# A change to a kernel

A Trainium2 kernel in raw Bass. Each change is traced through the code before it is run; then its result is given, and at the end why.

## The inputs

From the reference program:

~~~python
kernel_name = 'mk_gnn_preln_d2_gnn_r8_8cc54d'
~~~

The reference program's inputs, by name, type and shape:

~~~text
x: float32 [12500, 64]
src: int32 [212500]
dst: int32 [212500]
edge_attr_64: float32 [212500, 64]
L0_gnn_W1: float32 [64, 128]
L0_gnn_b1: float32 [128]
L0_gnn_W2: float32 [128, 64]
L0_gnn_b2: float32 [64]
L0_gnn_bn_gamma: float32 [64]
L0_gnn_bn_beta: float32 [64]
L1_gnn_W1: float32 [64, 64]
L1_gnn_b1: float32 [64]
L1_gnn_W2: float32 [64, 64]
L1_gnn_b2: float32 [64]
L1_gnn_ln_w: float32 [1]
L1_gnn_ln_b: float32 [1]
~~~

## The kernel

This version passes the check below. Parts that the changes do not touch are left out, as marked.

~~~python
from contextlib import ExitStack
import concourse.bass as bass
from concourse import mybir
ALU = mybir.AluOpType
ACT = mybir.ActivationFunctionType
F32 = mybir.dt.float32
I32 = mybir.dt.int32
F16 = mybir.dt.float16
BF16 = mybir.dt.bfloat16
FP8 = mybir.dt.float8e4
X = mybir.AxisListType.X
ds = bass.ds
P = 128
F = 64
FE = F + 1
HID = 128
PN = 125
W = 128
NT = 10
SUB = 5
NSUB = PN // SUB
XC = 3 * F + 2
AP_STEP = 4
NSLOT = 4
# ... lines 25 to 27 left out
NA = 4
NBANK = 4
TURN_GAP = 2.6
DENSE = (50, 67, 67)
# ... lines 32 to 37 left out
NCH = 4
def make_plan(k, D, built, groups, with_gather, at0):
# ... lines 40 to 42 left out
    pe, act, dve, sp, pool = [], [], [], [], []
    seq = []
    if k == 0:
        seq = [("built", w) for w in built]
    else:
        old = [w for w in range(D) if w not in built]
        n_b = 0
        for q in range(D):
            if n_b < len(built) and q >= 3 and (q - 2) * len(built) >= n_b * (D - 4):
                seq.append(("built", built[n_b]))
                n_b += 1
            else:
                seq.append(("loaded", old.pop(0)))
        assert not old and n_b == len(built)
    b = at0["b"]
    for q, (kind, w) in enumerate(seq):
        last = None
        if kind == "built":
# ... lines 61 to 92 left out
    for u, (due, kind, v) in enumerate(use):
        t = max(due, t + TURN_GAP)
        turn[kind, v] = u
        pe.append((t, "turn", u))
        dve.append((t + 2.1, "add", u))
    pe, act, dve, sp = ([(kind, v) for _, kind, v in sorted(e)] for e in (pe, act, dve, sp))
    gats = [n for n, g in enumerate(groups) if g in with_gather]
    return dict(D=D, seq=seq, built=built, groups=groups, gats=gats, gat_of={n: i for i, n in enumerate(gats)},
                use=[(kind, v) for _, kind, v in use], turn=turn, pe=pe, act=act, dve=dve, sp=sp, **at0)
def kernel_body(nc, x, src, dst, edge, W01, b01, W02, b02, gamma, beta,
                          W11, b11, W12, b12, ln_w, ln_b, out):
    N = x.shape[0]
    E = src.shape[0]
    J = N // PN
    G = E // (P * NT)
    R = (E - G * P * NT) // 2
    assert N == J * PN and 1 < R <= P and E == G * P * NT + 2 * R and PN == NSUB * SUB
    NG = G + 1
    JF = J * F
    JC = J // NCH
    assert J % NCH == 0 and J % 2 == 0 and J % AP_STEP == 0 and J // AP_STEP == NSUB
    D0, D1 = DENSE[0], DENSE[1]
    assert D1 == DENSE[2] and RED < D0 < D1
    QG = [(PN * d * (E // N) - MARGIN) // (P * NT) for d in DENSE]
    G0 = QG[0]
    KC = J * SUB
    NB0 = D0 * NSUB
    NBLD = (D0 + D1 - D0 + RED) * NSUB
    NC = (NBLD + P - 1) // P
    NROW = E // P
    NRB = (NROW + P - 1) // P
    SHIFT = RED * NSUB
    assert KC <= 512 and NROW * P <= E and NC * P <= 2048
    pe, act, dve, pool, sp = nc.tensor, nc.scalar, nc.vector, nc.gpsimd, nc.sync
    engines = [pe, act, dve, pool, sp]
    with ExitStack() as ctx:
        def sb(name, shape, dt=F32):
            return ctx.enter_context(nc.sbuf_tensor(name, shape, dt))
        def sem(name):
            return ctx.enter_context(nc.semaphore(name))
        tables = [nc.dram_tensor(f"table{k}", [N, 3 * F], BF16, kind="Internal").ap() for k in range(3)]
        deg_dram = nc.dram_tensor("deg_dram", [1, N], F32, kind="Internal").ap()
# ... lines 135 to 141 stand in the diff
        o_g = o_e + NEDGE * n_e
        o_S = o_g + NSLOT * NT * 3 * F // 2
        o_oh = o_S + NS * NT * W // 2
        n_oh = KC // 2
        o_ob = o_oh + NOH * n_oh
        n_ob = (PN + 1) // 2
        o_v = o_ob + NOH * n_ob
        o_q = o_v + 2 * F
        AR = o_q + 2 * FE
        acc = sb("acc", [P, N + W])
        arena = sb("arena", [P, AR])
        X1 = arena[:, 0:JF]
        C = arena[:, o_A:o_A + JF]
        H = arena[:, o_A + JF:o_A + 2 * JF]
        assert 2 * JF == NA * n_A and JF <= o_A and 2 * J <= AR - o_v
        mean = arena[:, o_v:o_v + J]
        var = arena[:, o_v + J:o_v + 2 * J]
        pst = arena[:, o_e:o_e + (J + 7) // 8 * F].rearrange("p (c f) -> p c f", f=F)
        srcT = sb("srcT", [P, NT, G - G0], I32)
# ... lines 161 to 163 left out
        iota1 = sb("iota1", [P, KC], F16)
        iota0 = sb("iota0", [P, W], F16)
        src_l = sb("src_l", [P, 2], I32)
        dst_l = sb("dst_l", [P, 2], I32)
        dstb_l = sb("dstb_l", [P, 1], I32)
        rel_l = sb("rel_l", [P, 5])
        relh_l = sb("relh_l", [P, 2], F16)
        base = sb("base", [1, NG], I32)
        iota = sb("iota", [P, W])
        rowid = sb("rowid", [P, 1], I32)
# ... lines 174 to 187 left out
        dis = sb("dis", [P, J])
        dis2 = sb("dis2", [P, J])
# ... lines 190 to 193 left out
        cnt = sb("cnt", [P, D1])
        run_i = sb("run_i", [P, NC], I32)
        run_f = sb("run_f", [P, 5, NC])
        first_f = sb("first_f", [P, NRB])
        run_first = sb("run_first", [P, NRB], I32)
        flag = sb("flag", [1, 1], I32)
        bad = sb("bad", [1, 2])
        g_src = sb("g_src", [P, NT], I32)
        g_dst = sb("g_dst", [P, NT], I32)
        g_cur = sb("g_cur", [P, NT])
        psum = ctx.enter_context(nc.psum_tensor("psum", [P, 8, 512], F32))
        ps_b = [psum[:, i, 0:KC] for i in range(NBANK)]
        ps_v = [psum[:, i, 0:3 * F + 1] for i in (4, 7)]
        ps_q = psum[:, 5, 0:3 * FE]
        ps_g = psum[:, 6, 0:W]
# ... lines 209 to 212 left out
        Xs = arena[:, 0:o_A].bitcast(BF16).rearrange("p (j x) -> p j x", x=XC)
        Xp = [Xs[:, :, i * F:(i + 1) * F] for i in range(3)]
        def part(o, k, n):
            return arena[:, o + k * n:o + (k + 1) * n]
        def A(k):
            return part(o_A, k, n_A).bitcast(FP8).rearrange("p (j d) -> p j d", d=P)
        def oh(k):
            return part(o_oh, k, n_oh).bitcast(F16)
        def ob(k):
            return part(o_ob, k, n_ob).bitcast(F16)[:, 0:PN]
        def ebuf(k, i=0):
            return part(o_e + k * n_e, i, NT * FE)
        def e3(k):
            upper = part(o_e, k, n_e).bitcast(BF16)[:, 1:2 * n_e:2]
            return upper.rearrange("p (s t f) -> p t s f", s=3, t=NT)
        def gbuf(n):
            return part(o_g, n, NT * 3 * F // 2).bitcast(BF16).rearrange("p (t f) -> p t f", f=3 * F)
        def sbuf(n):
            return part(o_S, n, NT * W // 2).bitcast(BF16).rearrange("p (t w) -> p t w", w=W)
        def vbuf(k):
            return part(o_v, k, F)
        def qbuf(k):
            return part(o_q, k, FE)
        order0 = []
        for n in range(max(G0, NG - G0)):
            order0 += [g for g in (G0 + n, n) if (g < NG if g >= G0 else n < G0) and (g != n or n < G0)]
        assert sorted(order0) == list(range(NG))
        l_src, l_dst, l_small, l_w, l_first = sem("l_src"), sem("l_dst"), sem("l_small"), sem("l_w"), sem("l_first")
# ... lines 241 to 247 stand in the diff
        v_tile, v_bad, v_flag = (sem(n) for n in ("v_tile", "v_bad", "v_flag"))
        p_turn, v_turn = sem("p_turn"), sem("v_turn")
        v_seq = sem("v_seq")
        v_mean, k_cen, v_cen, a_sq, v_var, a_sd, v_nrm = (
            sem(n) for n in ("v_mean", "k_cen", "v_cen", "a_sq", "v_var", "a_sd", "v_nrm"))
        a_spl, v_spl = sem("a_spl"), sem("v_spl")
        p_loop, a_loop, v_loop = sem("p_loop"), sem("a_loop"), sem("v_loop")
        v_set, a_dsq = sem("v_set"), sem("a_dsq")
        v_oh, p_bld, a_ev, p_app, v_fold = (sem(n) for n in ("v_oh", "p_bld", "a_ev", "p_app", "v_fold"))
        v_S, v_rest1, v_rest2, p_q, v_fq, p_win, v_add = (
            sem(n) for n in ("v_S", "v_rest1", "v_rest2", "p_q", "v_fq", "p_win", "v_add"))
        d_gat = [sem(f"d_gat{i}") for i in range(NSLOT)]
        d_edg = [sem(f"d_edg{i}") for i in range(NEDGE)]
        d_cnt = [sem(f"d_cnt{i}") for i in range(NA)]
        st_cnt = [sem(f"st_cnt{i}") for i in range(NA)]
        v_pass = sem("v_pass")
        p_hid, a_hid, p_up, v_up, p_sum, v_part = (
            sem(n) for n in ("p_hid", "a_hid", "p_up", "v_up", "p_sum", "v_part"))
        v_dis, a_dis, v_bnc, a_bsq, v_bvar, a_bsd, v_x1, v_w12 = (
            sem(n) for n in ("v_dis", "a_dis", "v_bnc", "a_bsq", "v_bvar", "a_bsd", "v_x1", "v_w12"))
        p_node, v_node = sem("p_node"), sem("v_node")
        v_fm, a_fsq, v_fv, a_fsd, v_fb, a_fin, v_out = (
            sem(n) for n in ("v_fm", "a_fsq", "v_fv", "a_fsd", "v_fb", "a_fin", "v_out"))
        t_src, t_dst, t_edg, t_gat, t_gd, t_cur, t_S, t_mm, t_add, t_end, t_go = (
            sem(n) for n in ("t_src", "t_dst", "t_edg", "t_gat", "t_gd", "t_cur", "t_S", "t_mm", "t_add", "t_end",
                             "t_go"))
        tally = {"seq": 0, "sum": 0}
        def V(ins):
            tally["seq"] += 1
            ins.then_inc(v_seq, 1)
            dve.wait_ge(v_seq, tally["seq"])
        edge_g = edge[0:G * P * NT, :].rearrange("(g p t) f -> g p t f", p=P, t=NT)
        edge_r = edge[G * P * NT:E, :].rearrange("(p t) f -> p t f", t=2)
        src_g = src[0:G * P * NT].rearrange("(g p t) -> g p t", p=P, t=NT)
        dst_g = dst[0:G * P * NT].rearrange("(g p t) -> g p t", p=P, t=NT)
        src_r = src[G * P * NT:E].rearrange("(p t) -> p t", t=2)
        dst_r = dst[G * P * NT:E].rearrange("(p t) -> p t", t=2)
        dst_row = dst[0:NROW * P].rearrange("(t e) -> t e", e=P)
        blocks = [(b, min(P, G - b)) for b in range(0, G, P)]
        NB = len(blocks)
        EG = P * NT
        NE = NC * P
        o_run = 2 * NB * EG
        assert o_run + 3 * NE <= N + W and 2 * NE <= o_run
# ... lines 292 to 297 stand in the diff
        o_t = o_w + 2 * NB * EG
        rel_r, src_r1 = (part(o_t, i, NE) for i in range(2))
        iota_s = part(o_t + 2 * NE, 0, NE // 2).bitcast(F16)
        less = [part(o_t, i, NE // 2).bitcast(BF16) for i in range(2)]
        onesb = part(o_t, 2, NE // 2).bitcast(BF16)[:, 0:P]
        iota_si = part(o_t, 0, NE).bitcast(I32)
        assert o_t + 2 * NE + NE // 2 <= o_v
        def by_run(t):
            return t.rearrange("p (c e) -> p c e", e=P)
        def per_run(t):
            return t.rearrange("p (c a) -> p c a", a=1).broadcast_to([P, NC, P])
        N_RAW = NB * 16
        N_SMALL = 5 * 16
        N_W = 12 * 16
        xv = x.rearrange("(j p) f -> p j f", p=PN)
        x1v = x1_dram.rearrange("(p j) f -> p (j f)", p=PN)
        outv = out.rearrange("(j p) f -> p j f", p=PN)
        assert 4 * NB <= 10
        nt_b = min(NT, 512 // G)
        turns = [(t0, min(nt_b, NT - t0)) for t0 in range(0, NT, nt_b)]
# ... lines 318 to 327 stand in the diff
        chunk = [(c * JC, (c + 1) * JC) for c in range(NCH)]
        def sp_load():
            for b in range(NRB):
                r = min(P, NROW - b * P)
                sp.dma_start(run_first[0:r, b:b + 1], dst_row[b * P:b * P + r, 0:1],
                             allow_slow_non_contiguous=True).then_inc(l_first, 16)
            for k, a, s in ((1, src, l_src), (0, dst, l_dst)):
                for b, (g0, r) in enumerate(blocks):
                    sp.dma_start(raw(k, b, r).bitcast(I32),
                                 a[g0 * EG:(g0 + r) * EG].rearrange("(g e) -> g e", e=EG)).then_inc(s, 16)
            sp.dma_start(base[0:1, 0:G], dst[0:G * EG].rearrange("(g e) -> e g", e=EG)[0:1, :],
                         allow_slow_non_contiguous=True).then_inc(l_small, 16)
            last = dst[G * EG:G * EG + 1].rearrange("(a b) -> a b", a=1)
            sp.dma_start(base[0:1, G:NG], last).then_inc(l_small, 16)
            sp.dma_start(src_l[0:R, :], src_r).then_inc(l_small, 16)
            sp.dma_start(dst_l[0:R, :], dst_r).then_inc(l_small, 16)
            sp.dma_start(dstb_l[0:R, :], last.broadcast_to([R, 1])).then_inc(l_small, 16)
            for t, a in ((w01[:, :], W01), (w02[:, :], W02), (w11[0:F, :], W11), (w12[0:F, :], W12),
                         (w11[F:F + 1, :], b11.rearrange("(a b) -> a b", a=1)),
                         (w12b[F:F + 1, :], b12.rearrange("(a b) -> a b", a=1))):
                sp.dma_start(t, a).then_inc(l_w, 16)
            sp.dma_start(b01c[:, :], b01.rearrange("(a b) -> a b", b=1)).then_inc(l_w, 16)
            for i, a in enumerate((b02, gamma, beta)):
                sp.dma_start(rows[:, i, :], a.rearrange("(a b) -> a b", a=1).broadcast_to([P, F])).then_inc(l_w, 16)
            for i, a in enumerate((ln_w, ln_b)):
                sp.dma_start(lnwb[:, i:i + 1],
# ... lines 354 to 360 stand in the diff
            act.wait_ge(l_dst, N_RAW)
            for b, (g0, r) in enumerate(blocks):
                act.copy(relf[b], raw(0, b, r).bitcast(I32)).then_inc(a_raw, 1)
        def act_runs():
            act.wait_ge(d_run, 2 * NC * 16)
# ... lines 366 to 382 stand in the diff
            dve.memset(epst[:, :], EPS)
            V(dve.memset(mm[:, :], 0.0))
            dve.memset(ones[:, :], 1.0)
            dve.memset(onesb[:, :], 1.0)
            V(dve.tensor_scalar(ident[:, :], iota[:, 0:P], rowf[:, 0:1], None, ALU.is_equal))
            dve.tensor_copy(identb[:, :], ident[:, :])
            dve.tensor_scalar(idscale[:, :], ident[:, :], 1.0 / SCALE, None, ALU.mult).then_inc(v_ident, 1)
            dve.wait_ge(v_ident, 1)
            bound, late, limit = run_f[:, 0, :], run_f[:, 3, :], run_f[:, 2, :]
            V(dve.tensor_copy(bound, run_i[:, :]))
            V(dve.tensor_scalar(late, bound, float(NB0), None, ALU.is_ge))
            V(dve.scalar_tensor_tensor(out=bound, in0=late, scalar=-float(SHIFT), in1=bound,
# ... lines 395 to 408 left out
        def pe_first_rows():
            for b in range(NRB):
                pe.wait_ge(v_less, b + 1)
                for q in range(0, NE, 512):
                    m = min(512, NE - q)
# ... lines 414 to 416 left out
        def dve_rows():
            dve.wait_ge(p_less, NRB)
            got = ps_r.rearrange("p b n -> p (b n)")[:, 0:NE]
# ... lines 420 to 449 left out
        def dve_keys():
# ... lines 451 to 453 left out
            it = iota[:, :].rearrange("p (a e) -> p a e", a=1).broadcast_to([P, NC, P])
# ... lines 455 to 482 left out
        def dve_edge_lists():
# ... lines 484 to 497 left out
            V(dve.tensor_scalar(mm[:, 0:1], mm[:, 14:15], float(W - 1), None, ALU.is_gt))
# ... lines 499 to 525 left out
                for b0, m in keyrows:
                    pe.wait_ge(v_turn, n - 1)
                    for b in range(m):
                        t = pe.transpose(ps_t[n % 2][:, b * P:(b + 1) * P], mat[:, (b0 + b) * P:(b0 + b + 1) * P],
                                         ident[:, :])
                    t.then_inc(p_turn, 1)
                    n += 1
        def dve_turn_keys():
            n = 2 * NTU
            for tgt in (keyT, modT):
                for b0, m in keyrows:
                    dve.wait_ge(p_turn, n + 1)
                    dve.tensor_copy(tgt[:, b0 * P:(b0 + m) * P], ps_t[n % 2][:, 0:m * P]).then_inc(v_turn, 1)
# ... lines 539 to 547 stand in the diff
                if c % 2:
                    dve.wait_ge(v_mean, k * NCH + c + 1)
                    dve.tensor_tensor(v3(H, j0, j1), v3(X1, j0, j1), bc_f(mean, j0, j1),
                                      ALU.subtract).then_inc(v_cen, 1)
            for c, (j0, j1) in enumerate(chunk):
                dve.wait_ge(a_sq, k * NCH + c + 1)
                dve.tensor_reduce(var[0:PN, j0:j1], v3(C, j0, j1), X, ALU.add).then_inc(v_var, 1)
            for c, (j0, j1) in enumerate(chunk):
                dve.wait_ge(a_sd, k * NCH + c + 1)
                V(dve.reciprocal(var[0:PN, j0:j1], var[0:PN, j0:j1]))
                if k == 1:
                    V(dve.tensor_tensor(var[0:PN, j0:j1], var[0:PN, j0:j1], dis[0:PN, j0:j1], ALU.mult))
                dve.scalar_tensor_tensor(out=v3(H, j0, j1), in0=v3(H, j0, j1), scalar=0.0, in1=bc_f(var, j0, j1),
                                         op0=ALU.max, op1=ALU.mult).then_inc(v_nrm, 1)
        def pool_norm(k):
            for c, (j0, j1) in enumerate(chunk):
                if c % 2 == 0:
                    pool.wait_ge(v_mean, k * NCH + c + 1)
                    pool.tensor_tensor(v3(H, j0, j1), v3(X1, j0, j1), bc_f(mean, j0, j1),
                                       ALU.subtract).then_inc(k_cen, 1)
        def act_norm(k):
            for c, (j0, j1) in enumerate(chunk):
                if c % 2:
                    act.wait_ge(v_cen, k * (NCH // 2) + c // 2 + 1)
                else:
                    act.wait_ge(k_cen, k * (NCH // 2) + c // 2 + 1)
                act.activation(C[0:PN, j0 * F:j1 * F], H[0:PN, j0 * F:j1 * F], ACT.Square).then_inc(a_sq, 1)
            for c, (j0, j1) in enumerate(chunk):
                act.wait_ge(v_var, k * NCH + c + 1)
                act.activation(var[0:PN, j0:j1], var[0:PN, j0:j1], ACT.Sqrt, bias=epst[0:PN, 0:1],
                               scale=1.0 / F).then_inc(a_sd, 1)
        def act_split(k, i, c):
            j0, j1 = chunk[c]
            if i == 0:
                act.wait_ge(v_nrm, k * NCH + c + 1)
            else:
                act.wait_ge(v_spl, k * 2 * NCH + (i - 1) * NCH + c + 1)
            act.copy(Xp[i][0:PN, j0:j1, :], v3(H if i == 0 else C, j0, j1)).then_inc(a_spl, 1)
        def dve_split(k, i, c):
            j0, j1 = chunk[c]
            dve.wait_ge(a_spl, k * 3 * NCH + i * NCH + c + 1)
            if i < 2:
                dve.tensor_tensor(v3(C, j0, j1), v3(H if i == 0 else C, j0, j1), Xp[i][0:PN, j0:j1, :],
                                  ALU.subtract).then_inc(v_spl, 1)
# ... lines 592 to 601 stand in the diff
        def pe_self_loops(k):
            pe.wait_ge(v_nrm, (k + 1) * NCH)
            for c, j0, j1 in loops:
                if c >= 2 and c % 2:
                    pe.wait_ge(v_loop, (k - 1) * L_DVE + (c - 2) // 2 + 1)
                elif c >= 2:
                    pe.wait_ge(a_loop, (k - 1) * L_ACT + (c - 2) // 2 + 1)
                for j in range(j0, j1):
                    t = pe.transpose(ps_h[c % 2][0:F, (j - j0) * PN:(j - j0 + 1) * PN],
                                     H[0:PN, j * F:(j + 1) * F], ident[0:PN, 0:PN])
                t.then_inc(p_loop, 1)
        def loop_got(c, j0, j1):
            return ps_h[c % 2][0:F, 0:(j1 - j0) * PN].rearrange("f (j p) -> f j p", p=PN)
# ... lines 615 to 624 left out
        def dve_enter(k):
            if k == 0:
                for q in range(NEDGE):
                    V(dve.memset(ebuf(q).rearrange("p (t f) -> p t f", f=FE)[:, :, F:FE], 1.0))
                dve.wait_ge(k_zero, 1)
# ... lines 630 to 632 left out
            if k < 2:
                dve.memset(Xs[0:PN, :, 3 * F:3 * F + 1], 1.0).then_inc(v_set, 1)
        def pe_enter(k):
            pe.wait_ge(a_spl, (k + 1) * 3 * NCH)
# ... lines 637 to 640 left out
        def act_enter(k):
            if k == 1:
                act.activation(acc[F:F + 1, 0:N], acc[F:F + 1, 0:N], ACT.Sqrt,
# ... lines 644 to 646 left out
        def pool_enter(k):
            pool.wait_ge(st_tab, tab_done(k))
        def sp_enter(k):
            sp.wait_ge(a_spl, (k + 1) * 3 * NCH)
            if k > 0:
                sp.wait_ge(p_loop, k * len(loops))
                for i in range(NA):
# ... lines 654 to 656 left out
        for k in range(3):
            built = (range(D0), range(D0 - RED, D1), ())[k]
# ... lines 659 to 666 left out
        got_cnt, kept_before, kept, n_got, n_kept = {}, {}, [], [0] * NA, [0] * NA
        last_b = {}
        for k in range(3):
            pl = plans[k]
            for i, n in enumerate(pl["gats"]):
                slot = (pl["g0"] + i) % NSLOT
                count[slot] += 16 * shape(pl["groups"][n])[1]
                gat_sum[k, n] = count[slot]
            b = pl["b"]
            for q, (kind, w) in enumerate(pl["seq"]):
                slot = (pl["d0"] + q) % NA
                kept_before[k, q] = n_kept[slot]
                if kind == "built":
                    n_kept[slot] += 16
                    b += NSUB
                    last_b[k, q] = b
                else:
                    n_got[slot] += 16
                    got_cnt[k, q] = n_got[slot]
            kept.append(list(n_kept))
        def dve_pass(k):
            pl = plans[k]
            fe = FE if k == 0 else F
            for kind, v in pl["dve"]:
                if kind == "oh":
# ... lines 692 to 694 left out
                    dve.tensor_scalar(oh(v % NOH), iota1[:, :], keyT[:, v:v + 1], None,
                                      ALU.is_equal).then_inc(v_oh, 1)
                elif kind == "S":
# ... lines 698 to 701 left out
                    if g < G:
                        rel = relT[:, :, g:g + 1].broadcast_to([P, NT, W])
                        it = iota0[:, :].rearrange("p (a w) -> p a w", a=1).broadcast_to([P, NT, W])
                        dve.tensor_tensor(S, rel, it, ALU.is_equal).then_inc(v_S, 1)
                    else:
                        rel = relh_l[0:R, :].rearrange("p (t a) -> p t a", a=1).broadcast_to([R, 2, W])
                        it = iota0[0:R, :].rearrange("p (a w) -> p a w", a=1).broadcast_to([R, 2, W])
                        dve.tensor_tensor(S[0:R, 0:2, :], rel, it, ALU.is_equal).then_inc(v_S, 1)
                elif kind in ("rest1", "rest2"):
                    parts, nt = shape(pl["groups"][v])
                    e, i = v % NEDGE, 0 if kind == "rest1" else 1
# ... lines 713 to 720 left out
                elif kind == "fold_q":
# ... lines 722 to 727 left out
                elif kind == "fold_v":
# ... lines 729 to 737 left out
                elif kind == "add":
# ... lines 739 to 743 left out
                    if kind_u == "grp":
                        g = pl["groups"][n]
                        b = dve.value_load(base[0:1, g:g + 1], min_val=0, max_val=N - 1)
                        win, got = acc[0:fe, ds(b, W)], ps_g[0:fe, :]
                    else:
                        w = pl["seq"][n][1]
                        win, got = acc[0:F, w * PN:(w + 1) * PN], ps_g[0:F, 0:PN]
                    dve.tensor_tensor(win, win, got, ALU.add).then_inc(v_add, 1)
            dve.wait_ge(v_add, pl["u0"] + len(pl["use"]))
        def pe_pass(k):
# ... lines 754 to 756 left out
            for kind, v in pl["pe"]:
                if kind == "bld":
# ... lines 759 to 763 left out
                elif kind == "app":
                    q, i = v
                    n = pl["d0"] + q
                    slot = n % NA
                    if i == 0:
                        if pl["seq"][q][0] == "built":
                            pe.wait_ge(a_ev, last_b[k, q])
                        else:
                            pe.wait_ge(d_cnt[slot], got_cnt[k, q])
                        if n >= 2:
                            pe.wait_ge(v_fold, n - 1)
                    for j in range(i * AP_STEP, (i + 1) * AP_STEP):
                        last = pe.matmul(ps_v[n % 2][0:PN, 0:xc], A(slot)[0:PN, j, 0:PN], Xs[0:PN, j, 0:xc],
                                         start=(j == 0), stop=(j == J - 1))
                    if i == NSUB - 1:
                        last.then_inc(p_app, 1)
                elif kind == "grp":
# ... lines 781 to 792 left out
                    if gathered:
                        slot = (pl["g0"] + pl["gat_of"][v]) % NSLOT
                        pe.wait_ge(d_gat[slot], gat_sum[k, v])
                        to = ps_q.rearrange("p (s f) -> p s f", s=3)[:, :, 0:F]
                        for t in range(nt):
                            last = pe.matmul(to, S[0:parts, t, :],
                                             gbuf(slot)[0:parts, t, :].rearrange("p (s f) -> p s f", s=3),
                                             start=(k > 0 and t == 0), stop=(t == nt - 1))
                    last.then_inc(p_q, 1)
                elif kind == "turn":
# ... lines 803 to 815 left out
        def act_pass(k):
            pl = plans[k]
            for kind, (b, q, i) in pl["act"]:
                n = pl["d0"] + q
                slot = n % NA
                if i == 0:
                    if n >= NA:
                        act.wait_ge(p_app, n - NA + 1)
                    if kept_before[k, q]:
                        act.wait_ge(st_cnt[slot], kept_before[k, q])
                act.wait_ge(p_bld, b + 1)
                act.activation(A(slot)[0:PN, :, i * SUB:(i + 1) * SUB],
                               ps_b[b % NBANK][0:PN, :].rearrange("p (j r) -> p j r", r=SUB), ACT.Copy,
                               scale=SCALE, saturate=False).then_inc(a_ev, 1)
        def pool_gather(k, i):
# ... lines 831 to 833 left out
            slot = (pl["g0"] + i) % NSLOT
            for t in range(nt):
                idx = srcT[:, t, g - G0:g - G0 + 1] if g < G else src_l[0:R, t:t + 1]
                pool.indirect_dma_start(
                    out=gbuf(slot)[0:parts, t, :], out_offset=None, in_=tables[k],
                    in_offset=bass.IndirectOffsetOnAxis(ap=idx, axis=0)).then_inc(d_gat[slot], 16)
# ... lines 840 to 843 left out
                    pool.wait_ge(p_q, pl["f0"] + pl["gats"][i - NSLOT] + 1)
                pool_gather(k, i)
        def sp_pass(k):
            pl = plans[k]
            for kind, v in pl["sp"]:
                if kind == "edges":
                    g = pl["groups"][v]
                    parts, nt = shape(g)
                    if v >= NEDGE:
                        sp.wait_ge(p_q, v - NEDGE + 1)
                    to = ebuf(v % NEDGE).rearrange("p (t f) -> p t f", f=FE)
                    sp.dma_start(to[0:parts, 0:nt, 0:F], edge_g[g] if g < G else edge_r).then_inc(d_edg[v % NEDGE], 16)
# ... lines 856 to 862 stand in the diff
                    slot = n % NA
                    if v >= NA:
# ... lines 865 to 871 stand in the diff
            dve.wait_ge(v_fold, plans[k]["d0"] + DENSE[k])
            dve.tensor_reduce(mm[0:PN, 15:16], cnt[0:PN, 0:DENSE[k]], X, ALU.add).then_inc(v_chk, 1)
            dve.wait_ge(p_sum, SUM_CHECK[k])
            V(dve.tensor_scalar(bad[0:1, 1:2], ps_s[0:1, 0:1], SCALE * QG[k] * EG, None, ALU.is_equal))
            V(dve.tensor_scalar(bad[0:1, 1:2], bad[0:1, 1:2], -1.0, 1.0, ALU.mult, ALU.add))
            V(dve.tensor_tensor(bad[0:1, 0:1], bad[0:1, 0:1], bad[0:1, 1:2], ALU.max))
            dve.tensor_copy(flag[:, :], bad[0:1, 0:1]).then_inc(v_flag, 1)
        def pe_check(k):
            pe.wait_ge(v_chk, k + 1)
            pe.matmul(ps_s[0:1, 0:1], mm[0:PN, 15:16], ones[0:PN, 0:1], start=True, stop=True).then_inc(p_sum, 1)
        SUM_CHECK = (2, 5)
        SUM_BN = (3, 4)
        SUM_GN = (6, 7)
        def slow_begin(k):
            if k == 0:
                dve.memset(acc[:, :], 0.0).then_inc(t_cur, 1)
# ... lines 888 to 905 left out
        def slow_group(k, g, parts, nt):
# ... lines 907 to 922 left out
            for t in range(nt):
                pool.indirect_dma_start(
                    out=gb[0:parts, t, :], out_offset=None, in_=tables[k],
# ... lines 926 to 949 left out
            with nc.Fori(0, (N + W - 1) // W, 1, engines=[pe.engine, dve.engine]) as w:
                cur = g_cur[0:parts, 0:nt].rearrange("p (t a) -> p t a", a=1).broadcast_to([parts, nt, W])
                it = iota[0:parts, :].rearrange("p (a w) -> p a w", a=1).broadcast_to([parts, nt, W])
# ... lines 953 to 968 left out
                dve.tensor_scalar(g_cur[0:parts, 0:nt], g_cur[0:parts, 0:nt], float(W), None,
                                  ALU.subtract).then_inc(t_cur, 1)
                win = acc[0:rows_a, ds(w * W, W)]
                dve.tensor_tensor(win, win, ps_g[0:rows_a, 0:W], ALU.add).then_inc(t_add, 1)
# ... lines 973 to 1002 left out
        hbuf = [H[:, i * 500:(i + 1) * 500] for i in range(3)]
        hid = [(j, min(J, j + JH)) for j in range(0, J, JH)]
# ... lines 1005 to 1036 left out
        def dve_perceptron():
            dve.wait_ge(l_w, N_W)
            for c in range(NU):
                a = hid[2 * c][0]
                last = min(2 * c + 1, NH - 1)
                j1 = hid[last][1]
                dve.wait_ge(p_up, last + 1)
                dve.tensor_tensor(v3(C, a, j1), ps_t[c % 2][0:PN, 0:(j1 - a) * F].rearrange("p (j f) -> p j f", f=F),
                                  bc_row(rows[0:PN, 0, :], j1 - a), ALU.add).then_inc(v_up, 1)
                dve.wait_ge(v_up, c + 1)
                V(dve.tensor_reduce(pst[0:PN, c, :], C[0:PN, a * F:j1 * F].rearrange("p (j f) -> p f j", f=F), X,
                                    ALU.add))
        def sp_degrees():
# ... lines 1050 to 1064 stand in the diff
            V(dve.tensor_tensor(dis2[0:PN, :], dis[0:PN, :], dis[0:PN, :], ALU.mult))
        def act_degrees():
            act.wait_ge(v_dis, 1)
            act.activation(dis[0:PN, :], dis[0:PN, :], ACT.Sqrt).then_inc(a_dis, 1)
        def pe_node_sum(n, *terms):
            for i, t in enumerate(terms):
                last = pe.matmul(ps_s[0:PN, 0:n], ones[0:PN, 0:PN], t, start=(i == 0), stop=(i == len(terms) - 1))
            last.then_inc(p_sum, 1)
        def dve_batch_norm():
            dve.tensor_reduce(st[0:PN, 3, :], pst[0:PN, 0:NU, :].rearrange("p c f -> p f c"), X,
                              ALU.add).then_inc(v_part, 1)
            dve.wait_ge(p_sum, SUM_BN[0])
            V(dve.tensor_scalar(st[0:PN, 0, :], ps_s[0:PN, 0:F], 1.0 / N, None, ALU.mult))
            for c, (j0, j1) in enumerate(chunk):
                dve.tensor_tensor(v3(C, j0, j1), v3(C, j0, j1), bc_row(st[0:PN, 0, :], JC),
                                  ALU.subtract).then_inc(v_bnc, 1)
            for c, (j0, j1) in enumerate(chunk):
                dve.wait_ge(a_bsq, c + 1)
                V(dve.tensor_reduce(pst[0:PN, c, :], H[0:PN, j0 * F:j1 * F].rearrange("p (j f) -> p f j", f=F), X,
                                    ALU.add))
            dve.tensor_reduce(st[0:PN, 3, :], pst[0:PN, 0:NCH, :].rearrange("p c f -> p f c"), X,
                              ALU.add).then_inc(v_part, 1)
            dve.wait_ge(p_sum, SUM_BN[1])
            dve.tensor_scalar(st[0:PN, 2, :], ps_s[0:PN, 0:F], 1.0 / N, None, ALU.mult).then_inc(v_bvar, 1)
# ... lines 1089 to 1091 left out
            dve.wait_ge(k_xb, 1)
            for c, (j0, j1) in enumerate(chunk):
                V(dve.tensor_tensor(v3(C, j0, j1), v3(C, j0, j1), bc_row(st[0:PN, 2, :], JC), ALU.mult))
                dve.tensor_tensor(v3(X1, j0, j1), v3(X1, j0, j1), v3(C, j0, j1), ALU.add).then_inc(v_x1, 1)
            dve.wait_ge(v_x1, NCH)
            V(dve.tensor_scalar(w12a[:, :], w12[0:F, :], GW, None, ALU.mult))
            dve.scalar_tensor_tensor(out=w12b[0:F, :], in0=w12[0:F, :], scalar=1.0 - GW, in1=w12a[:, :],
                                     op0=ALU.mult, op1=ALU.add).then_inc(v_w12, 1)
        def pe_batch_norm():
            pe.wait_ge(v_part, 1)
            pe_node_sum(F, st[0:PN, 3, :])
            pe.wait_ge(v_part, 2)
            pe_node_sum(F, st[0:PN, 3, :])
        def act_batch_norm():
            for c, (j0, j1) in enumerate(chunk):
                act.wait_ge(v_bnc, c + 1)
                act.activation(H[0:PN, j0 * F:j1 * F], C[0:PN, j0 * F:j1 * F], ACT.Square).then_inc(a_bsq, 1)
            act.wait_ge(v_bvar, 1)
            act.activation(st[0:PN, 2, :], st[0:PN, 2, :], ACT.Sqrt, bias=epst[0:PN, 0:1]).then_inc(a_bsd, 1)
# ... lines 1111 to 1117 stand in the diff
            pe.wait_ge(v_pass, k + 1)
            pe.wait_ge(a_dsq, 1)
            pe.wait_ge(v_w12, 1)
            for c, (j0, j1) in enumerate(nodes):
                if c >= 2:
                    pe.wait_ge(v_node, (k - 1) * NN + c - 1)
                for j in range(j0, j1):
                    t = pe.matmul(ps_t[c % 2][0:PN, (j - j0) * F:(j - j0 + 1) * F], acc_j[0:F + 1, j, :], wt[:, :],
                                  start=True, stop=True)
                t.then_inc(p_node, 1)
        def node_got(c):
            j0, j1 = nodes[c]
            return ps_t[c % 2][0:PN, 0:(j1 - j0) * F].rearrange("p (j f) -> p j f", f=F)
        done_by = [next(c for c, (j0, j1) in enumerate(nodes) if j1 >= a1) for a0, a1 in chunk]
        def dve_conv1():
            for c, (j0, j1) in enumerate(nodes):
                dve.wait_ge(p_node, c + 1)
                dve.scalar_tensor_tensor(out=v3(H, j0, j1), in0=node_got(c), scalar=0.0, in1=bc_f(dis2, j0, j1),
                                         op0=ALU.max, op1=ALU.mult).then_inc(v_node, 1)
        def act_split2():
            for i in range(3):
                for d, (j0, j1) in enumerate(chunk):
                    if i == 0:
                        act.wait_ge(v_node, done_by[d] + 1)
                    else:
                        act.wait_ge(v_spl, 2 * 2 * NCH + (i - 1) * NCH + d + 1)
                    act.copy(Xp[i][0:PN, j0:j1, :], v3(H if i == 0 else C, j0, j1)).then_inc(a_spl, 1)
        def dve_conv2():
            for c, (j0, j1) in enumerate(nodes):
                dve.wait_ge(p_node, NN + c + 1)
                dve.scalar_tensor_tensor(out=v3(C, j0, j1), in0=node_got(c), scalar=0.0, in1=bc_f(dis, j0, j1),
                                         op0=ALU.max, op1=ALU.mult).then_inc(v_node, 1)
                dve.wait_ge(v_node, NN + c + 1)
                V(dve.tensor_reduce(mm[0:PN, c:c + 1], C[0:PN, j0 * F:j1 * F], X, ALU.add))
        half = JF // 2
        def dve_graph_norm():
            dve.tensor_reduce(sc[0:PN, 0:1], mm[0:PN, 0:NN], X, ALU.add).then_inc(v_part, 1)
            dve.wait_ge(p_sum, SUM_GN[0])
            dve.tensor_scalar(sc[0:PN, 1:2], ps_s[0:PN, 0:1], -1.0 / (N * F), None, ALU.mult).then_inc(v_fm, 1)
            dve.wait_ge(v_fm, 1)
            V(dve.tensor_scalar(H[0:PN, half:JF], C[0:PN, half:JF], sc[0:PN, 1:2], None, ALU.add))
            dve.tensor_tensor_reduce(H[0:PN, half:JF], H[0:PN, half:JF], H[0:PN, half:JF], 1.0, 0.0, ALU.mult,
                                     ALU.add, sc[0:PN, 4:5]).then_inc(v_part, 1)
            dve.wait_ge(p_sum, SUM_GN[1])
            dve.tensor_scalar(sc[0:PN, 3:4], ps_s[0:PN, 0:1], 1.0 / (N * F), None, ALU.mult).then_inc(v_fv, 1)
            dve.wait_ge(a_fsd, 1)
            V(dve.reciprocal(sc[0:PN, 3:4], sc[0:PN, 3:4]))
# ... lines 1165 to 1171 stand in the diff
                                  ALU.add).then_inc(v_out, 1)
        def pe_graph_norm():
            pe.wait_ge(v_part, 3)
            pe_node_sum(1, sc[0:PN, 0:1])
            pe.wait_ge(v_part, 4)
            pe.wait_ge(a_fsq, 1)
            pe_node_sum(1, sc[0:PN, 2:3], sc[0:PN, 4:5])
        def act_graph_norm():
            act.wait_ge(v_fm, 1)
            act.activation(H[0:PN, 0:half], C[0:PN, 0:half], ACT.Square, bias=sc[0:PN, 1:2],
                           accum_out=sc[0:PN, 2:3]).then_inc(a_fsq, 1)
            act.wait_ge(v_fv, 1)
            act.activation(sc[0:PN, 3:4], sc[0:PN, 3:4], ACT.Sqrt, bias=epst[0:PN, 0:1]).then_inc(a_fsd, 1)
            act.wait_ge(v_fb, 1)
            for c, (j0, j1) in enumerate(chunk):
                act.activation(C[0:PN, j0 * F:j1 * F], C[0:PN, j0 * F:j1 * F], ACT.Identity, bias=sc[0:PN, 5:6],
# ... lines 1188 to 1202 stand in the diff
            pe_first_rows()
            pe_turn_src()
            pe_turn_lists()
            pe_turn_keys()
            pe_enter(0)
        def act_first():
            act_load()
            act_norm(0)
            for i in range(3):
                for c in range(NCH):
                    act_split(0, i, c)
            act_runs()
            act_enter(0)
        def dve_first():
# ... lines 1217 to 1224 left out
            for i in range(3):
                for c in range(NCH):
# ... lines 1227 to 1230 left out
        def pool_first():
# ... lines 1232 to 1236 left out
            pool.memset(acc[:, :], 0.0).then_inc(k_zero, 1)
# ... lines 1238 to 1240 left out
        def sp_first():
            sp_load()
            sp_table(0)
            sp.wait_ge(v_turn, N_TURN)
            sp.wait_ge(v_set, 1)
            sp_enter(0)
        def pe_second():
            pe_perceptron()
            pe_batch_norm()
            pe_self_loops(1)
            pe_enter(1)
        def act_second():
            act_perceptron()
# ... lines 1254 to 1260 stand in the diff
            act_self_loops(1)
            act_enter(1)
        def dve_second():
            dve_perceptron()
            dve_degrees()
            dve_batch_norm()
            dve_norm(1)
            for i in range(3):
                for c in range(NCH):
                    dve_split(1, i, c)
            dve_self_loops(1)
            dve_enter(1)
        def pool_second():
# ... lines 1274 to 1285 left out
        def pe_self_loops2():
            pe.wait_ge(v_node, NN)
            for c, j0, j1 in loops:
# ... lines 1289 to 1292 left out
                for j in range(j0, j1):
                    t = pe.transpose(ps_h[c % 2][0:F, (j - j0) * PN:(j - j0 + 1) * PN],
                                     H[0:PN, j * F:(j + 1) * F], ident[0:PN, 0:PN])
# ... lines 1296 to 1300 left out
        def dve_third():
            dve_conv1()
            for i in range(3):
                for c in range(NCH):
# ... lines 1305 to 1336 left out
def kernel(**inputs):
# ... lines 1338 to 1343 left out
    for name in _INS:
        a = _np.ascontiguousarray(inputs[name])
        arrays[f"in_{name}_dram"] = a
        args.append(nc.dram_tensor(f"in_{name}_dram", a.shape, _mybir.dt.from_np(a.dtype), kind="ExternalInput").ap())
    out = nc.dram_tensor("out_0_dram", inputs['x'].shape, _mybir.dt.float32, kind="ExternalOutput").ap()
# ... lines 1349 to 1351 left out
~~~

## The check

Each version is built for the chip and then run in the instruction-level simulator with its race detector on. The run must end, and the outputs must be finite and agree with the reference within bounds. A version can fail by a data race, a semaphore race, a deadlock, NaN or inf, wrong values, a read of memory that it has not written, or a refusal by the build. The simulator fills memory that was never written with NaN and refuses most reads of bytes that still belong to an earlier tile. The race detector takes semaphore waits and drains, with what follows from them, as order. Queue order serves between TensorE's matmuls and transposes, except in the row-tile case below; on another engine it does not order a compute instruction's write after an earlier compute instruction's read, whatever the distance. It also counts as data races, when nothing orders them, two engines on one PSUM bank and 32-partition quadrant, reads included; two matmuls from different row tiles of one tiling mode into one bank and quadrant; and two Pool instructions in which different Q7 cores both read or both write the same 16 partitions, the cores being counted from each operand's start partition. A wait on an engine's compute instruction covers its earlier compute instructions. Most reads of SBUF or PSUM bytes last written under another tensor's name are refused, padding included.

## Change 1, to the kernel above

~~~diff
--- before.py
+++ after.py
@@ -135,7 +135,7 @@
         x1_dram = nc.dram_tensor("x1_dram", [N, F], F32, kind="Internal").ap()
         o_A = J * XC // 2
         n_A = J * P // 4
-        counts = nc.dram_tensor("counts", [D1, PN, n_A], I32, kind="Internal").ap()
+        counts = nc.dram_tensor("counts", [D1, P, n_A], I32, kind="Internal").ap()
         o_w = o_A + NA * n_A
         o_e = o_w
         n_e = 3 * NT * FE
@@ -241,7 +241,7 @@
         l_x = [sem(f"l_x{c}") for c in range(NCH)]
         l_xr = sem("l_xr")
         st_tab, st_deg, st_x1, st_out = sem("st_tab"), sem("st_deg"), sem("st_x1"), sem("st_out")
-        k_iota, k_zero, k_xb = sem("k_iota"), sem("k_zero"), sem("k_xb")
+        k_iota, k_spare, k_zero, k_xb = sem("k_iota"), sem("k_spare"), sem("k_zero"), sem("k_xb")
         a_raw, a_run = sem("a_raw"), sem("a_run")
         v_ident, v_first, v_less, p_less = (sem(n) for n in ("v_ident", "v_first", "v_less", "p_less"))
         v_row, d_row, v_run, d_run, v_key = (sem(n) for n in ("v_row", "d_row", "v_run", "d_run", "v_key"))
@@ -292,6 +292,9 @@
         def raw(k, b, r):
             return acc[0:r, (k * NB + b) * EG:(k * NB + b + 1) * EG]
         rows_i, runs_i, rund_i = (acc[:, o_run + i * NE:o_run + (i + 1) * NE].bitcast(I32) for i in range(3))
+        seed_w = acc[:, o_run + 3 * NE:o_run + 3 * NE + W].bitcast(I32)
+        seed_k = acc[:, o_run + 3 * NE + W:o_run + 3 * NE + W + KC].bitcast(I32)
+        assert o_run + 3 * NE + W + KC <= N + W
         fl, okay = (acc[:, i * NE:(i + 1) * NE] for i in range(2))
         relf = [part(o_w, b, EG)[0:r] for b, (g0, r) in enumerate(blocks)]
         srcf = [part(o_w, NB + b, EG)[0:r] for b, (g0, r) in enumerate(blocks)]
@@ -318,10 +321,15 @@
         keyrows = [(b0, min(4, NC - b0)) for b0 in range(0, NC, 4)]
         NTU = len(turns)
         N_TURN = 2 * NTU + 2 * len(keyrows)
+        def bands():
+            return (0, PN // 16 * 16), (PN // 16 * 16, PN)
+        NBAND = 2
         def bc_f(t, j0, j1):
             return t[0:PN, j0:j1].rearrange("p (j a) -> p j a", a=1).broadcast_to([PN, j1 - j0, F])
         def v3(t, j0, j1):
             return t[0:PN, j0 * F:j1 * F].rearrange("p (j f) -> p j f", f=F)
+        def v3p(t, p0, p1, j0, j1):
+            return t[p0:p1, j0 * F:j1 * F].rearrange("p (j f) -> p j f", f=F)
         def bc_row(t, n):
             return t.rearrange("p (a f) -> p a f", a=1).broadcast_to([PN, n, F])
         acc_j = acc[:, 0:N].rearrange("f (j p) -> f j p", p=PN)
@@ -354,7 +362,8 @@
                              a.rearrange("(a b) -> a b", a=1).broadcast_to([P, 1])).then_inc(l_w, 16)
         def act_load():
             for c, (j0, j1) in enumerate(chunk):
-                act.dma_start(v3(X1, j0, j1), xv[:, j0:j1, :]).then_inc(l_x[c], 16)
+                for p0, p1 in bands():
+                    act.dma_start(v3p(X1, p0, p1, j0, j1), xv[p0:p1, j0:j1, :]).then_inc(l_x[c], 16)
             act.wait_ge(l_src, N_RAW)
             for b, (g0, r) in enumerate(blocks):
                 act.copy(srcf[b], raw(1, b, r).bitcast(I32)).then_inc(a_raw, 1)
@@ -366,17 +375,20 @@
             act.wait_ge(p_less, NRB)
             act.copy(src_r1, runs_i).then_inc(a_run, 1)
         def pool_iotas():
-            pool.iota(H[:, 0:W].bitcast(I32), pattern=[[1, W]], base=0, channel_multiplier=0).then_inc(k_iota, 1)
+            pool.iota(seed_w, pattern=[[1, W]], base=0, channel_multiplier=0).then_inc(k_iota, 1)
             pool.iota(rowid[:, :], pattern=[[0, 1]], base=0, channel_multiplier=1).then_inc(k_iota, 1)
-            pool.iota(C[:, 0:KC].bitcast(I32), pattern=[[1, KC]], base=1, channel_multiplier=0).then_inc(k_iota, 1)
+            pool.iota(seed_k, pattern=[[1, KC]], base=1, channel_multiplier=0).then_inc(k_iota, 1)
             pool.iota(run_i[:, :], pattern=[[P, NC]], base=0, channel_multiplier=1).then_inc(k_iota, 1)
             pool.iota(iota_si[:, 0:NB0], pattern=[[1, NB0]], base=0, channel_multiplier=0).then_inc(k_iota, 1)
             pool.iota(iota_si[:, NB0:NE], pattern=[[1, NE - NB0]], base=NB0 - SHIFT,
                       channel_multiplier=0).then_inc(k_iota, 1)
+            pool.wait_ge(k_iota, 6)
+            pool.memset(arena[PN // 32 * 32:P, o_A:o_A + NA * n_A], 0.0).then_inc(k_spare, 1)
+            pool.wait_ge(k_spare, 1)
         def dve_constants():
             dve.wait_ge(k_iota, 6)
-            V(dve.tensor_copy(iota1[:, :], C[:, 0:KC].bitcast(I32)))
-            V(dve.tensor_copy(iota[:, :], H[:, 0:W].bitcast(I32)))
+            V(dve.tensor_copy(iota1[:, :], seed_k))
+            V(dve.tensor_copy(iota[:, :], seed_w))
             V(dve.tensor_copy(iota0[:, :], iota[:, :]))
             V(dve.tensor_copy(rowf[:, :], rowid[:, :]))
             V(dve.tensor_copy(iota_s[:, :], iota_si[:, :]))
@@ -539,9 +551,10 @@
                     n += 1
             dve.wait_ge(v_turn, N_TURN)
         def dve_norm(k):
+            dve.wait_ge(k_spare, 1)
             for c, (j0, j1) in enumerate(chunk):
                 if k == 0:
-                    dve.wait_ge(l_x[c], 16)
+                    dve.wait_ge(l_x[c], NBAND * 16)
                 V(dve.tensor_reduce(mean[0:PN, j0:j1], v3(X1, j0, j1), X, ALU.add))
                 dve.tensor_scalar(mean[0:PN, j0:j1], mean[0:PN, j0:j1], 1.0 / F, None,
                                   ALU.mult).then_inc(v_mean, 1)
@@ -592,10 +605,11 @@
         def sp_table(k):
             for c, (j0, j1) in enumerate(chunk):
                 sp.wait_ge(a_spl, k * 3 * NCH + 2 * NCH + c + 1)
-                sp.dma_start(tables[k].rearrange("(j p) f -> p j f", p=PN)[:, j0:j1, :],
-                             Xs[0:PN, j0:j1, 0:3 * F]).then_inc(st_tab, 16)
+                for p0, p1 in bands():
+                    sp.dma_start(tables[k].rearrange("(j p) f -> p j f", p=PN)[p0:p1, j0:j1, :],
+                                 Xs[p0:p1, j0:j1, 0:3 * F]).then_inc(st_tab, 16)
         def tab_done(k):
-            return (k + 1) * NCH * 16
+            return (k + 1) * NCH * NBAND * 16
         loops = [(c, j0, min(J, j0 + 4)) for c, j0 in enumerate(range(0, J, 4))]
         L_ACT = (len(loops) + 1) // 2
         L_DVE = len(loops) // 2
@@ -856,7 +870,7 @@
                 elif kind == "keep":
                     slot = (pl["d0"] + v) % NA
                     sp.wait_ge(a_ev, last_b[k, v])
-                    sp.dma_start(counts[pl["seq"][v][1]], part(o_A, slot, n_A)[0:PN, :].bitcast(I32)).then_inc(
+                    sp.dma_start(counts[pl["seq"][v][1]], part(o_A, slot, n_A).bitcast(I32)).then_inc(
                         st_cnt[slot], 16)
                 elif kind == "fetch":
                     n = pl["d0"] + v
@@ -865,7 +879,7 @@
                         sp.wait_ge(p_app, n - NA + 1)
                     if kept_before[k, v]:
                         sp.wait_ge(st_cnt[slot], kept_before[k, v])
-                    sp.dma_start(part(o_A, slot, n_A)[0:PN, :].bitcast(I32), counts[pl["seq"][v][1]]).then_inc(
+                    sp.dma_start(part(o_A, slot, n_A).bitcast(I32), counts[pl["seq"][v][1]]).then_inc(
                         d_cnt[slot], 16)
         v_chk = sem("v_chk")
         def dve_check(k):
@@ -1050,15 +1064,17 @@
             sp.wait_ge(v_pass, 1)
             sp.dma_start(deg_dram, acc[F:F + 1, 0:N]).then_inc(st_deg, 16)
             sp.wait_ge(st_deg, 16)
-            sp.dma_start(v3(X1, 0, J), xv).then_inc(l_xr, 16)
-            sp.dma_start(dis[0:PN, :], deg_dram.rearrange("a (j p) -> (a p) j", p=PN),
-                         allow_slow_non_contiguous=True).then_inc(st_deg, 16)
+            for p0, p1 in bands():
+                sp.dma_start(v3p(X1, p0, p1, 0, J), xv[p0:p1]).then_inc(l_xr, 16)
+            for p0, p1 in bands():
+                sp.dma_start(dis[p0:p1, :], deg_dram.rearrange("a (j p) -> (a p) j", p=PN)[p0:p1, :],
+                             allow_slow_non_contiguous=True).then_inc(st_deg, 16)
         def pool_residual():
-            pool.wait_ge(l_xr, 16)
+            pool.wait_ge(l_xr, NBAND * 16)
             pool.wait_ge(l_w, N_W)
             pool.tensor_tensor(v3(X1, 0, J), v3(X1, 0, J), bc_row(rows[0:PN, 2, :], J), ALU.add).then_inc(k_xb, 1)
         def dve_degrees():
-            dve.wait_ge(st_deg, 32)
+            dve.wait_ge(st_deg, 16 + NBAND * 16)
             dve.tensor_scalar(dis[0:PN, :], dis[0:PN, :], 1.0, None, ALU.add).then_inc(v_dis, 1)
             dve.wait_ge(a_dis, 1)
             V(dve.reciprocal(dis[0:PN, :], dis[0:PN, :]))
@@ -1111,7 +1127,8 @@
         def sp_x1():
             for c, (j0, j1) in enumerate(chunk):
                 sp.wait_ge(v_x1, c + 1)
-                sp.dma_start(x1v[:, j0 * F:j1 * F], X1[0:PN, j0 * F:j1 * F]).then_inc(st_x1, 16)
+                for p0, p1 in bands():
+                    sp.dma_start(x1v[p0:p1, j0 * F:j1 * F], X1[p0:p1, j0 * F:j1 * F]).then_inc(st_x1, 16)
         nodes = [(j, min(J, j + 8)) for j in range(0, J, 8)]
         NN = len(nodes)
         def pe_by_node(k, wt):
@@ -1165,7 +1182,7 @@
             V(dve.tensor_tensor(sc[0:PN, 3:4], sc[0:PN, 3:4], lnwb[0:PN, 0:1], ALU.mult))
             dve.scalar_tensor_tensor(out=sc[0:PN, 5:6], in0=sc[0:PN, 1:2], scalar=sc[0:PN, 3:4],
                                      in1=lnwb[0:PN, 1:2], op0=ALU.mult, op1=ALU.add).then_inc(v_fb, 1)
-            dve.wait_ge(l_xr, 32)
+            dve.wait_ge(l_xr, 2 * NBAND * 16)
             for c, (j0, j1) in enumerate(chunk):
                 dve.wait_ge(a_fin, c + 1)
                 dve.tensor_tensor(X1[0:PN, j0 * F:j1 * F], X1[0:PN, j0 * F:j1 * F], C[0:PN, j0 * F:j1 * F],
@@ -1188,15 +1205,17 @@
                                scale=sc[0:PN, 3:4]).then_inc(a_fin, 1)
         def sp_reload_x1():
             sp.wait_ge(v_pass, 3)
-            sp.dma_start(X1[0:PN, :], x1v).then_inc(l_xr, 16)
+            for p0, p1 in bands():
+                sp.dma_start(X1[p0:p1, :], x1v[p0:p1, :]).then_inc(l_xr, 16)
         def sp_store():
             for c, (j0, j1) in enumerate(chunk):
                 sp.wait_ge(v_out, c + 1)
-                sp.dma_start(outv[:, j0:j1, :], v3(X1, j0, j1)).then_inc(st_out, 16)
-            sp.wait_ge(st_out, NCH * 16)
+                for p0, p1 in bands():
+                    sp.dma_start(outv[p0:p1, j0:j1, :], v3p(X1, p0, p1, j0, j1)).then_inc(st_out, 16)
+            sp.wait_ge(st_out, NCH * NBAND * 16)
             sp.wait_ge(st_tab, tab_done(2))
-            sp.wait_ge(st_x1, NCH * 16)
-            sp.wait_ge(st_deg, 32)
+            sp.wait_ge(st_x1, NCH * NBAND * 16)
+            sp.wait_ge(st_deg, 16 + NBAND * 16)
             for i in range(NA):
                 sp.wait_ge(st_cnt[i], kept[2][i])
         def pe_first():
@@ -1254,7 +1273,7 @@
             act_degrees()
             act_batch_norm()
             act_norm(1)
-            act.wait_ge(st_x1, NCH * 16)
+            act.wait_ge(st_x1, NCH * NBAND * 16)
             for i in range(3):
                 for c in range(NCH):
                     act_split(1, i, c)
~~~

### Trace

1. The hunks in order.
- `counts` grows from `[D1, PN, n_A]` to `[D1, P, n_A]`.
- New semaphore `k_spare`.
- New views `seed_w`, `seed_k` in `acc` behind `rund_i`, with an assert.
- `bands()` gives partitions (0,112) and (112,125); `NBAND = 2`; `v3p`.
- `act_load`: two DMAs per chunk on `l_x[c]`.
- `pool_iotas`: two iotas move from `H`, `C` to the seeds; a new memset of `arena[96:128, o_A:o_A + NA*n_A]` increments `k_spare`.
- `dve_constants` reads the seeds.
- `dve_norm` waits `k_spare`; `l_x[c]` wait becomes 32.
- `sp_table`, `tab_done`: doubled on `st_tab`.
- `keep` and `fetch` move 128 partitions, on `st_cnt`, `d_cnt`.
- `sp_degrees`, `pool_residual`, `dve_degrees`: bands on `l_xr`, `st_deg`.
- `sp_x1`: bands on `st_x1`.
- `dve_graph_norm`: `l_xr` wait 64.
- `sp_reload_x1`, `sp_store`: bands and final waits.
- `act_second`: `st_x1` wait doubled.

2. Sizes. `J // AP_STEP == NSUB` with `NSUB = 25` gives J = 100, N = 12500, JF = 6400, JC = 25, KC = 500. `n_A = 3200`, `o_A = 100*194/2 = 9700`. The memset covers columns 9700 to 22500, which is `C` and `H` together, and all four `A` slots. `NBLD = (67 + RED)*25` lies above 1675 and `NC*P <= 2048`, so NE is 1792, 1920 or 2048.

3. Does the new assert hold? `o_run = 2*NB*1280`, and `4*NB <= 10` gives NB at most 2. The existing `2*NE <= o_run` needs at least 3584, so NB = 2 and `o_run = 5120`. With NE = 2048 the seeds end at 5120 + 6144 + 128 + 500 = 11892, under N + W = 12628. The seeds lie past `raw` (0 to 5120), `fl`, `okay` and the three run views, so nothing overlaps. SBUF does not grow.

4. Seeds: written by Pool iota under the name `acc`, read by DVE after `dve.wait_ge(k_iota, 6)` under the same name. Does `pool.memset(acc[:, :], 0.0)` in `pool_first` overwrite them before DVE has copied them? The copies are `V(...)` calls at the head of `dve_constants`, so any later DVE increment covers them. That memset also wipes `raw`, which ACT copies into `relf` for DVE's use, so its place is behind list work; its waits, lines 1232 to 1236, are left out. The write after the iota on Pool itself is closed by the new `pool.wait_ge(k_iota, 6)`.

5. The spare memset as an instruction. GpSimd, SBUF, fp32, start partition `125 // 32 * 32 = 96`, 32 partitions, 12800 elements. The printed Pool instructions before it are the six iotas, fenced by `pool.wait_ge(k_iota, 6)`; everything behind is fenced by `pool.wait_ge(k_spare, 1)`. The rule on different Q7 cores touching the same 16 partitions, counted from start partition 96, therefore finds a wait on each side. `k_spare` has one increment, so every `wait_ge(k_spare, 1)`, at k = 0 and k = 1, is met by that one.

6. Who else touches `C`/`H` on partitions 96 to 124 early? First writers are in the norm. DVE's `tensor_tensor(v3(H...))` follows `dve.wait_ge(k_spare, 1)`. `pool_norm` follows Pool's own wait, and also waits `v_mean`, raised after DVE's wait. `act_norm` writes `C` after `k_cen` or `v_cen`, both downstream. The neighbours: X1 ends at 6400 and `Xs` at 9700, below the memset; `relf`, `srcf`, `iota_si` start at `o_w = 22500` or later, above it. The removed iotas into `H` and `C` take no wait with them: `k_iota` still counts six. Pool reaches the memset after iotas only, so no cycle shows in the printed lines.

7. The wider `keep`. It reads partitions 0 to 127 of a slot after `sp.wait_ge(a_ev, last_b[k, v])`. Partitions 125 to 127 were written by the memset, and `a_ev` comes from ACT after `act_norm(0)`, which orders it behind `k_spare`. Partitions 0 to 124 are read as before; their bytes d = 125..127 were written by the norm under the name `arena`, since `C` and `H` cover all 12800 columns on `0:PN`. A DMA copy as I32 does no arithmetic on them.

8. The wider `fetch`. It reads `counts[w]`, all 128 rows of which a `keep` wrote. It writes rows 125 to 127 of the slot: earlier accesses there are the memset, earlier keeps (`sp.wait_ge(st_cnt[slot], kept_before[k, v])`) and earlier fetches to the slot (`sp.wait_ge(p_app, n - NA + 1)`, whose matmuls waited `d_cnt[slot]`). `hbuf` spans 128 partitions of `H` in the second phase, after pass 0; a later keep reading those rows copies written bytes, and `A(slot)[0:PN, j, 0:PN]` never consumes them. The waits of the perceptron and of `sp_enter` are partly left out; the same whole-DMA waits that guard rows 0 to 124 cover the three added rows. Each keep and fetch stays one DMA of 16, so `n_kept` and `n_got` are unchanged.

9. Counts, each tested for a wait that a part of the increments could meet.
- `l_x[c]`: two DMAs, wait 32, the full total.
- `st_tab`: 4 chunks × 2 × 16 = 128 per k; `tab_done` gives 128, 256, 384. Table k+1 is issued only after `a_spl` of the next phase; the totals are whole sets.
- `st_deg`: store 16, `sp.wait_ge(st_deg, 16)` before the loads are issued, then 32 more; DVE and `sp_store` wait 48.
- `l_xr`: `sp_degrees` brings 32, `pool_residual` waits 32. The reload is held by `sp.wait_ge(v_pass, 3)`, long after `k_xb`, so it cannot fill the first wait; it brings 64, and DVE waits `2*NBAND*16 = 64`.
- `st_x1`: 8 DMAs, 128; `act_second` and `sp_store` wait 128.
- `st_out`: 8 DMAs, wait 128.
The Trainium skill, DMA: Bandwidth & Descriptors, warns that with two DMAs on one semaphore an intermediate count proves nothing; each printed wait here takes the sum of everything issued. Waits on these semaphores in left-out lines such as 1274 to 1285 cannot be seen.

10. Band shapes. (0,112) and (112,125) tile 0 to 125 with no gap. Source and destination take the same `p0:p1` on dim 0 in every pair, `xv[p0:p1]` being `[112,100,64]` and `[13,100,64]` against `v3p(X1, p0, p1, 0, J)`. The element-wise `dis` load puts 112 × 100 / 16 = 700 descriptors on an engine, and the 13-row band 100 each, far under 65,535.

11. Weighing. No printed line yields a fault. The riskiest new access is the Pool memset over partitions 96 to 124 of `C` and `H`, closed by `dve.wait_ge(k_spare, 1)` at the head of `dve_norm` and by `pool.wait_ge(k_spare, 1)`. The remaining doubt is the clearing of `acc` against DVE's seed reads, whose waits are not printed; a miss there would show as a data race. The version is expected to pass.

Verdict before the run: it passes the check (chance of passing: 76 in 100).

### Result

The version passed the check. It also gave the right result on a Trainium2 chip.

## Why change 1 passed

A near version failed with a data race:

~~~text
RaceCondition: Serialization hazard (Pool instruction with Q7 core 6 writing SBUF partitions 96-111 then Pool instruction with Q7 core 0 writing SBUF partitions 96-111): the earlier instruction is Pool instruction #11 and engine Pool is only synchronized with Pool instructions through #4 when the current instruction issues; two Q7 cores both reading, or both writing, the same 16 SBUF partitions at the same time can corrupt data and hang the Pool engine (seen on trn2 hardware). Make the Pool engine wait for the earlier instruction's completion before it issues the current one.
Earlier instruction:
[cut]
~~~

From that version to this one:

~~~diff
--- before.py
+++ after.py
@@ -383,5 +383,7 @@
             pool.iota(iota_si[:, NB0:NE], pattern=[[1, NE - NB0]], base=NB0 - SHIFT,
                       channel_multiplier=0).then_inc(k_iota, 1)
+            pool.wait_ge(k_iota, 6)
             pool.memset(arena[PN // 32 * 32:P, o_A:o_A + NA * n_A], 0.0).then_inc(k_spare, 1)
+            pool.wait_ge(k_spare, 1)
         def dve_constants():
             dve.wait_ge(k_iota, 6)
~~~

The weak point is the new `pool.memset(arena[PN // 32 * 32:P, o_A:o_A + NA * n_A], 0.0)`, which starts at partition 96 and directly follows six iotas that start at partition 0. The deciding rule comes from the message: two different Q7 cores must not both write the same 16 partitions without a completion wait between them. It is stated by partition, so the memset's columns, 9700 to 22500, lying apart from the iota outputs does not help.

The near version lacks both Pool waits. Its message names core 6 and then core 0 writing partitions 96-111. An iota from partition 0 gives those partitions to core 96/16 = 6; the memset, counted from its own start, gives them to core 0. Instruction #11 is likely the last iota and the later one likely the memset. `pool.wait_ge(k_iota, 6)` closes that pair. The iotas need no wait among themselves, since they share a start partition and write disjoint bytes. `pool.wait_ge(k_spare, 1)` guards the reverse pair with the next Pool instruction; removing it alone was not run.

The Trainium skill, GPSIMD Engine Reference, agrees that consecutive Pool instructions are no barrier between cores. The near version on a chip: not run.

The trace in hindsight. Step 5 decided it: it applied the Q7 rule from start partition 96 and found a wait on each side of the memset. No step's conclusion was found false, but step 9 miscounts in saying that the reload "brings 64": `sp_reload_x1` adds two DMAs of 16, 32, which takes the `l_xr` total to the awaited 64. Step 11 named the right access but credited only the `k_spare` waits; the near version's message points to `pool.wait_ge(k_iota, 6)`. Step 4 rested on a guess about where the unprinted waits place `pool.memset(acc[:, :], 0.0)`; steps 8 and 9 rested partly on left-out waits of the perceptron, `sp_enter` and `pool_second`. The pass settles these for the race detector: it reported no race between the clearing of `acc` and the seed reads, and no stale wait count.

To carry over. When a change adds a Pool instruction whose operand starts at a different partition from its Pool neighbours, check for a wait on the previous Pool instruction's completion and one on its own before the next, even where the columns do not overlap.
